# A change to a kernel

A Trainium2 kernel in raw Bass. Each change is traced through the code before it is run; then its result is given, and at the end why.

## The inputs

The reference program's inputs, by name, type and shape:

~~~text
x: float32 [16, 128, 128]
ctx_1024: float32 [16, 128, 128]
L0_xattn_Wq: float32 [16, 128, 64]
L0_xattn_Wk: float32 [16, 128, 64]
L0_xattn_Wv: float32 [16, 128, 64]
L0_xattn_Wo: float32 [1024, 128]
L0_ffn_w_gate: float32 [352, 128]
L0_ffn_w_up: float32 [352, 128]
L0_ffn_w_down: float32 [128, 352]
L1_xattn_Wq: float32 [128, 1024]
L1_xattn_Wk: float32 [128, 1024]
L1_xattn_Wv: float32 [128, 1024]
L1_xattn_Wk_ip: float32 [128, 1024]
L1_xattn_Wv_ip: float32 [128, 1024]
L1_xattn_Wo: float32 [1024, 128]
L1_xattn_bo: float32 [128]
L1_ffn_rw1: float32 [128, 512]
L1_ffn_rb1: float32 [512]
L1_ffn_rw2: float32 [512, 8]
L1_ffn_rb2: float32 [8]
L1_ffn_w1: float32 [8, 128, 512]
L1_ffn_b1: float32 [8, 512]
L1_ffn_w2: float32 [8, 512, 128]
L1_ffn_b2: float32 [8, 128]
~~~

## The kernel

This version passes the check below. Parts that the changes do not touch are left out, as marked.

~~~python
from contextlib import ExitStack
import concourse.bass as bass
from concourse import mybir
ALU = mybir.AluOpType
ACT = mybir.ActivationFunctionType
AX_X = mybir.AxisListType.X
F32 = mybir.dt.float32
F32R = mybir.dt.float32r
I32 = mybir.dt.int32
U32 = mybir.dt.uint32
P = 128
B, S, D = 16, 128, 128
H, HD = 16, 64
INNER = H * HD
PAIR = 2
GROUPS = B // PAIR
HB = 4
BLOCKS = H // HB
STEPS = BLOCKS * 2
TILES = HB * HD // P
TEXT = 77
FF = 352
FT = [(0, 128), (128, 128), (256, FF - 256)]
QB = 16
E, HID, TOPK = 8, 512, 2
KT_HID = HID // P
QUAD = 4
QUADS = B // QUAD
EPS = 1e-5
NEG = -1e30
MAGIC = 1.5 * 2.0 ** 22
EXPONENT = 0x7F800000
FFN_REST = (2 * PAIR * FF + 2 * 3 * PAIR * FF // QB + 4 * PAIR * D + 4 * FF + len(FT) * D
# ... lines 34 to 36 left out
MOE_COLS = HID + E * HID
def build_program(nc, x, ctx_in, L0_Wq, L0_Wk, L0_Wv, L0_Wo, w_gate, w_up, w_down,
                  L1_Wq, L1_Wk, L1_Wv, L1_Wk_ip, L1_Wv_ip, L1_Wo, L1_bo,
                  rw1, rb1, rw2, rb2, w1, b1, w2, b2, out):
    keep = ExitStack()
    def sem(name):
        return keep.enter_context(nc.semaphore(name))
    def sbuf(name, shape, dt=F32, mem=None):
        return (mem or keep).enter_context(nc.sbuf_tensor(name, shape, dt))
    def psum_banks(names, mem):
        return [mem.enter_context(nc.psum_tensor(n, [P, 512], F32)) for n in names]
    with keep:
        x_sb = sbuf("x_sb", [P, B, D])
        ctxT_hi = sbuf("ctxT_hi", [P, GROUPS, S, PAIR], F32R)
        ctxT_lo = sbuf("ctxT_lo", [P, GROUPS, S, PAIR], F32R)
        xnT_hi = sbuf("xnT_hi", [P, B, S], F32R)
        xnT_lo = sbuf("xnT_lo", [P, B, S], F32R)
        ident = sbuf("ident", [P, P])
        minus_half = sbuf("minus_half", [P, B])
        eps_sb = sbuf("eps_sb", [P, PAIR])
        fmean = sbuf("fmean", [P, 3, PAIR])
        fms = sbuf("fms", [P, 3, PAIR])
        frstd = sbuf("frstd", [P, 3, PAIR])
        fsq = sbuf("fsq", [P, PAIR, D])
        fz = sbuf("fz", [P, PAIR, D])
        ones_row = sbuf("ones_row", [1, P])
        iota_e = sbuf("iota_e", [P, E])
        mem = ExitStack()
        Wo = [sbuf("Wo0", [P, INNER // P, D], F32, mem), None]
        l0_hi = sbuf("l0_hi", [P, 3, INNER], F32R, mem)
        l0_lo = sbuf("l0_lo", [P, 3, INNER], F32R, mem)
        causal = sbuf("causal", [P, S], F32, mem)
        mem.close()
        moe_hi = sbuf("moe_hi", [P, MOE_COLS], F32R)
        moe_lo = sbuf("moe_lo", [P, MOE_COLS], F32R)
# ... lines 72 to 87 left out
        NQ = PAIR * FF
# ... lines 89 to 108 left out
        gates_dram = nc.dram_tensor("gates_scratch", (E, B, S), F32, kind="Internal").ap()
# ... lines 110 to 118 left out
        QT = [sbuf(f"QT{i}", [P, TILES, PAIR, S], F32, mem) for i in range(2)]
        KT = [sbuf(f"KT{i}", [P, TILES, PAIR, S], F32, mem) for i in range(2)]
        V = [sbuf(f"V{i}", [P, PAIR, HB * HD], F32, mem) for i in range(2)]
# ... lines 122 to 141 left out
        idx_f = sbuf("idx_f", [P, B, TOPK], F32, mem)
        gate_p = sbuf("gate_p", [P, 4, B], F32, mem)
        pick = sbuf("pick", [P, TOPK, B, E], F32, mem)
        gates = sbuf("gates", [P, B, E], F32, mem)
# ... lines 146 to 181 left out
            def __init__(self, eng, name):
                self.eng, self.sem, self.n = eng, sem(name), 0
            def rebase(self, n):
                self.n = n
            def mark(self, ins):
                ins.then_inc(self.sem, 1)
                self.n = self.n + 1
            def need(self):
                self.eng.wait_ge(self.sem, self.n)
            def link(self, ins):
                ins.then_inc(self.sem, 1)
                self.n = self.n + 1
                self.eng.wait_ge(self.sem, self.n)
        def wait_pos(eng, s, n):
            if not isinstance(n, int) or n > 0:
                eng.wait_ge(s, n)
        SS = {k: sem(k) for k in
              ("scores_ready", "masked", "shifted", "exp_ready", "sums_ready", "probs_ready", "pT_ready",
# ... lines 200 to 202 left out
               "tanh", "gate_read", "up", "h", "hq", "hT", "hT_copied", "down", "x_ffn", "centerC", "msC", "rstdC", "xnC",
               "tC", "hiC", "loC", "centerD", "msD", "rstdD", "xnD", "tD", "hiD", "loD")}
        NG = 2 * GROUPS
        SEGS = [[(0, S)], [(0, TEXT), (TEXT, S)]]
        def l1w(name):
            cols = slice(L1_W[name], L1_W[name] + INNER)
            return l1_hi[:, cols], l1_lo[:, cols]
        def l0w(i):
            return l0_hi[:, i, :], l0_lo[:, i, :]
        WQ = [l0w(0), l1w("Wq")]
        WK = [[l0w(1)], [l1w("Wk"), l1w("Wk_ip")]]
        WV = [[l0w(2)], [l1w("Wv"), l1w("Wv_ip")]]
        def groups_of(G, g):
            if isinstance(G, int):
                return {k: v if 0 <= v < GROUPS else None
                        for k, v in (("n", G - GROUPS + 3), ("a", G - GROUPS + 2), ("c", G - GROUPS + 1), ("d", G - GROUPS - 1))}
            return {"n": g + 3, "a": g + 2, "c": g + 1, "d": g - 1}
        def trunk(eng, step):
            for s in range(STEPS):
                step(0, 0, s, 0, 0, first=True, f=groups_of(0, 0))
            with eng.Fori(1, GROUPS - 3) as g:
                for s in range(STEPS):
                    step(g, g, s, 0, 0, f={"n": None, "a": None, "c": None, "d": None})
            for G in range(GROUPS - 3, GROUPS):
                for s in range(STEPS):
                    step(G, G, s, 0, 0, nxt=G // (GROUPS - 1), f=groups_of(G, G))
            for s in range(STEPS):
                step(GROUPS, 0, s, 1, 0, f=groups_of(GROUPS, 0))
            for s in range(STEPS):
                step(GROUPS + 1, 1, s, 1, 1, f=groups_of(GROUPS + 1, 1))
            with eng.Fori(2, GROUPS - 3) as g:
                for s in range(STEPS):
                    step(g + GROUPS, g, s, 1, 1, f=groups_of(g + GROUPS, g))
            for G in range(NG - 3, NG):
                for s in range(STEPS if G < NG - 1 else STEPS + 5):
                    f = groups_of(G if s < STEPS else NG, 0)
                    step(G, G - GROUPS, s, 1, 1, last=G == NG - 1, f=f)
        def three_pass(pe, psum, w, w_cols, act_hi, act_lo, start=True, stop=True):
            hi, lo = w
            nc.tensor.matmul(psum, lo[:, w_cols], act_hi, start=start, stop=False)
            nc.tensor.matmul(psum, hi[:, w_cols], act_lo, start=False, stop=False)
            return nc.tensor.matmul(psum, hi[:, w_cols], act_hi, start=False, stop=stop)
        def trunk_tensor(pe):
# ... lines 246 to 262 left out
            def project_v(m, G, hb, lay, last):
# ... lines 264 to 276 left out
                ins.then_inc(SS["v_ready"], 1)
            def slot(s, n, a, c, d):
                if s == 2 and c is not None:
                    pe.wait_ge(SS["hq"], c + 1)
                    if a is not None:
                        pe.wait_ge(SS["loA"], a + 1)
                    for b in range(PAIR):
                        for t, (r0, rn) in enumerate(FT):
                            ins = nc.tensor.transpose(pf[b][0:rn, t * S:(t + 1) * S], silu_h[:, b, r0:r0 + rn],
                                                      ident[:, :])
                        ins.then_inc(SS["hT"], 1)
                if s == 0 and a is not None:
                    pe.wait_ge(SS["xq"], a + 1)
                    if isinstance(a, int) and a == 0:
                        pe.wait_ge(SS["w_lo"], 2)
                        pe.wait_ge(SS["w_hi"], 3)
                    wait_pos(pe, SS["h"], a)
                    wait_pos(pe, SS["loD"], a - 3)
                    for b in range(PAIR):
                        ins = nc.tensor.transpose(pf[0][:, b * S:(b + 1) * S], fx[:, b, :], ident[:, :])
                    ins.then_inc(SS["tA"], 1)
                if s == 3 and c is not None:
                    pe.wait_ge(SS["hT_copied"], PAIR * (c + 1))
                    for b in range(PAIR):
                        for t, (r0, rn) in enumerate(FT):
                            ins = nc.tensor.matmul(pf[1][:, b * D:(b + 1) * D], hqT[0:rn, b, t, :], dnT[0:rn, t, :],
                                                   start=(t == 0), stop=(t == len(FT) - 1))
                    ins.then_inc(SS["down"], 1)
                if s in (4, 6) and a is not None:
                    i = s // 2 - 2
                    if i == 0:
                        pe.wait_ge(SS["loA"], a + 1)
                        wait_pos(pe, SS["x_ffn"], a)
                    else:
                        pe.wait_ge(SS["gate_read"], a + 1)
                        wait_pos(pe, SS["loC"], a)
                    for b in range(PAIR):
                        dst = pf[b][:, 0:FF]
                        nc.tensor.matmul(dst, fqT_lo[:, b, :], guT_hi[:, i, :], start=True, stop=False)
                        nc.tensor.matmul(dst, fqT_hi[:, b, :], guT_lo[:, i, :], start=False, stop=False)
                        ins = nc.tensor.matmul(dst, fqT_hi[:, b, :], guT_hi[:, i, :], start=False, stop=True)
                    ins.then_inc(SS["gate"] if i == 0 else SS["up"], 1)
                if s == 5 and c is not None:
                    pe.wait_ge(SS["xnC"], c + 1)
                    if a is not None:
                        pe.wait_ge(SS["gate_read"], a + 1)
                    for b in range(PAIR):
                        ins = nc.tensor.transpose(pf[1][:, b * S:(b + 1) * S], fy[:, b, :], ident[:, :])
                    ins.then_inc(SS["tC"], 1)
                if s == 7 and d is not None:
                    pe.wait_ge(SS["xnD"], d + 1)
                    if a is not None:
                        pe.wait_ge(SS["h"], a + 1)
                    wait_pos(pe, SS["loD"], d)
                    for b in range(PAIR):
                        ins = nc.tensor.transpose(pf[0][:, b * S:(b + 1) * S], fz[:, b, :], ident[:, :])
                    ins.then_inc(SS["tD"], 1)
            def step(G, g, s, lay, prev, first=False, last=False, nxt=None, f=None):
                n = G * STEPS + s
                nxt = lay if nxt is None else nxt
# ... lines 337 to 415 left out
        def trunk_scalar(act):
            def copy_q(m, hb):
                act.wait_ge(SS["q_ready"], m + 1)
                nc.scalar.activation(QT[hb % 2][:, :, :, :].rearrange("p t b s -> p (t b s)"),
                                     ps_proj[(3 * hb + 1) % 2][:, :], ACT.Copy,
                                     scale=float(HD) ** -0.5).then_inc(SS["q_copied"], 1)
            def copy_k(m, hb):
                act.wait_ge(SS["k_ready"], m + 1)
                nc.scalar.activation(KT[hb % 2][:, :, :, :],
                                     ps_proj[(3 * hb) % 2][:, :].rearrange("p (t s b) -> p t b s", t=TILES, b=PAIR),
                                     ACT.Copy).then_inc(SS["k_copied"], 1)
            def mean_square(g, which, src, name):
                act.wait_ge(SS["center" + name], g + 1)
                wait_pos(act, SS["rstd" + name], 2 * g - 1)
                for b in range(PAIR):
                    ins = nc.scalar.activation(fsq[:, b, :], src[:, b, :], ACT.Square, scale=float(D) ** -0.5,
                                               accum_out=fms[:, which, b:b + 1])
                ins.then_inc(SS["ms" + name], 1)
            def high(g, bank, name):
                act.wait_ge(SS["t" + name], g + 1)
                nc.scalar.activation(xnT_hi[:, bass.ds(g * PAIR, PAIR), :],
                                     bank[:, 0:PAIR * S].rearrange("p (b s) -> p b s", b=PAIR),
                                     ACT.Copy).then_inc(SS["hi" + name], 1)
            def early_slot(s, n, a, c, d):
# ... lines 440 to 445 left out
                if s == 6 and d is not None:
                    mean_square(d, 2, fz, "D")
            def slot(s, n, a, c, d):
                if s == 0 and a is not None:
                    act.wait_ge(SS["tA"], a + 1)
                    wait_pos(act, SS["up"], a)
                    nc.scalar.activation(fqT_hi[:, :, :].rearrange("p b s -> p (b s)"), pf[0][:, 0:PAIR * S],
                                         ACT.Copy).then_inc(SS["hiA"], 1)
                if s == 2 and c is not None:
                    for b in range(PAIR):
                        act.wait_ge(SS["hT"], PAIR * c + b + 1)
                        if b == 0:
                            wait_pos(act, SS["down"], c)
                        nc.scalar.activation(hqT[:, b, 0:2, :].rearrange("p t s -> p (t s)"),
                                             pf[b][:, 0:2 * S], ACT.Copy)
                        nc.scalar.activation(hqT[0:FT[2][1], b, 2, :], pf[b][0:FT[2][1], 2 * S:3 * S],
                                             ACT.Copy).then_inc(SS["hT_copied"], 1)
                if s == 4 and a is not None:
                    act.wait_ge(SS["gate"], a + 1)
                    wait_pos(act, SS["h"], a)
                    for b in range(PAIR):
                        ins = nc.scalar.activation(silu_h[:, b, :], pf[b][:, 0:FF], ACT.Tanh, scale=0.5)
                    ins.then_inc(SS["tanh"], 1)
                if s == 7 and d is not None:
                    high(d, pf[0], "D")
            def step(G, g, s, lay, prev, first=False, last=False, nxt=None, f=None):
                n = G * STEPS + s
                if s < STEPS:
# ... lines 474 to 478 left out
                if s < STEPS:
# ... lines 480 to 487 left out
                    nc.scalar.activation(scores[s % 4][:, :, :], scores[s % 4][:, :, :],
                                         ACT.Exp).then_inc(SS["exp_ready"], 1)
                if first:
                    weights_high(act, s)
# ... lines 492 to 515 left out
        def trunk_vector(dve):
            chain, count = Chain(dve, "t_chain"), {}
            def update_x(mr, g):
                dve.wait_ge(SS["out_ready"], mr + 1)
                wait_pos(dve, SS["x_updated"], mr)
                xs = x_sb[:, bass.ds(g * PAIR, PAIR), :]
                nc.vector.tensor_tensor(xs, ps_heads[:, 0:PAIR * D].rearrange("p (b d) -> p b d", b=PAIR), xs,
                                        ALU.add).then_inc(SS["x_updated"], 1)
            def over_keys(v, width):
                return v.rearrange("p (h a) -> p h a", a=1).broadcast_to([P, HB, width])
            def bc_d(v):
                return v.rearrange("p (b a) -> p b a", a=1).broadcast_to([P, PAIR, D])
            def bc_q(v):
                return v.rearrange("p (n a) -> p n a", a=1).broadcast_to([P, v.shape[-1], QB])
            def blocks(t, n):
                return t[:, 0:n].rearrange("p (n q) -> p n q", q=QB)
            def q_max(qs, src, n):
                chain.mark(nc.vector.tensor_reduce(qs[:, 2, 0:n // QB], src, AX_X, ALU.max,
                                                   apply_absolute_value=True))
# ... lines 535 to 542 left out
            def q_divide(qs, dst, src):
                chain.need()
                chain.mark(nc.vector.tensor_tensor(dst, src, bc_q(qs[:, 1, 0:src.shape[1]]), ALU.mult))
            def q_exponent(xn, n):
                chain.need()
                chain.mark(nc.vector.tensor_scalar(q_c[:, 0:n].bitcast(I32), xn[:, 0:n].bitcast(I32), EXPONENT,
                                                   None, ALU.bitwise_and))
            def q_magic(n):
                chain.need()
                chain.mark(nc.vector.tensor_scalar(q_c[:, 0:n], q_c[:, 0:n], 1.0, MAGIC, ALU.max, ALU.mult))
            def q_round(xn, n):
                chain.need()
                chain.mark(nc.vector.tensor_tensor(xn[:, 0:n], xn[:, 0:n], q_c[:, 0:n], ALU.add))
            def q_back(xn, n):
                chain.need()
                chain.mark(nc.vector.tensor_tensor(xn[:, 0:n], xn[:, 0:n], q_c[:, 0:n], ALU.subtract))
            def q_scaled(qs, dst, src):
                chain.need()
                return nc.vector.tensor_tensor(dst, src, bc_q(qs[:, 0, 0:src.shape[1]]), ALU.mult)
# ... lines 562 to 585 left out
            def row_sums(which, xs):
                chain.mark(nc.vector.tensor_reduce(fmean[:, which, :], xs, AX_X, ALU.add))
            def center(which, dst, xs, name):
                chain.need()
                nc.vector.scalar_tensor_tensor(out=dst[:, :, :], in0=bc_d(fmean[:, which, :]), scalar=-1.0 / D,
                                               in1=xs, op0=ALU.mult, op1=ALU.add).then_inc(SS["center" + name], 1)
            def scale_rows(g, which, dst, name):
                dve.wait_ge(SS["rstd" + name], 2 * g + 2)
                return nc.vector.tensor_tensor(dst[:, :, :], dst[:, :, :], bc_d(frstd[:, which, :]), ALU.mult)
            def low(g, bank, name):
                dve.wait_ge(SS["hi" + name], g + 1)
                nc.vector.tensor_tensor(xnT_lo[:, bass.ds(g * PAIR, PAIR), :],
                                        bank[:, 0:PAIR * S].rearrange("p (b s) -> p b s", b=PAIR),
                                        xnT_hi[:, bass.ds(g * PAIR, PAIR), :].bitcast(F32),
                                        ALU.subtract).then_inc(SS["lo" + name], 1)
            def x_of(g):
                return x_sb[:, bass.ds(g * PAIR, PAIR), :]
            NX, NH = PAIR * D, PAIR * FF
            fx_flat = fx[:, :, :].rearrange("p b d -> p (b d)")
            fxv = fx[:, :, :].rearrange("p b (n q) -> p (b n) q", q=QB)
            hv = silu_h[:, :, :].rearrange("p b (n q) -> p (b n) q", q=QB)
            def slot(s, part, n, a, c, d):
                at = (s, part)
                if n is not None:
# ... lines 610 to 675 left out
                if a is not None:
# ... lines 677 to 695 left out
                    if at == (7, 2):
                        q_divide(q_scale[1], blocks(q_xn, NH), hv)
            def step(G, g, s, lay, prev, first=False, last=False, nxt=None, f=None):
                n = G * STEPS + s
                def part(i):
                    if first and i in (1, 3) and s < 5:
                        quantise_weights(11 + 2 * s + i // 2)
                    if first and i == 0:
                        weights_low(dve, s)
                    slot(s % STEPS, i, **f)
                if s == 0:
                    if isinstance(G, int) and G == GROUPS + 1:
# ... lines 708 to 718 left out
                if s < STEPS:
# ... lines 720 to 729 left out
                    for i, (k0, k1) in enumerate(SEGS[lay]):
                        ins = nc.vector.tensor_reduce(neg_max[:, s % 4, i, :], src[:, :, k0:k1], AX_X, ALU.max,
                                                      negate=True)
                    ins.then_inc(SS["max_ready"], 1)
                part(0)
# ... lines 735 to 740 left out
                part(1)
                if s < STEPS:
                    dve.wait_ge(SS["max_ready"], n + 1)
                    for i, (k0, k1) in enumerate(SEGS[lay]):
                        ins = nc.vector.tensor_tensor(sc[:, :, k0:k1], src[:, :, k0:k1],
                                                      over_keys(neg_max[:, s % 4, i, :], k1 - k0), ALU.add)
                    ins.then_inc(SS["shifted"], 1)
                if (s >= 1 or not first) and s - 1 < STEPS:
                    dve.wait_ge(SS["sum_ready"], n)
                    nc.vector.reciprocal(rsums[:, p4, 0:len(SEGS[before]), :],
                                         sums[:, p4, 0:len(SEGS[before]), :]).then_inc(SS["sums_ready"], 1)
                part(2)
                part(3)
            setup_vector(dve, quantise_weights)
            trunk(dve, step)
            for s in (5, 6, 7):
                for i in range(4):
                    slot(s, i, None, None, None, GROUPS - 1)
        def trunk_gpsimd(pool):
            def stage(G, g, lay):
                for i, (k0, k1) in enumerate(SEGS[lay]):
                    for st, src in ((st_hi, ctxT_hi), (st_lo, ctxT_lo)):
                        ins = nc.gpsimd.tensor_copy(st[i][:, :, k0:k1],
                                                    src[:, bass.ds(g, 1), k0:k1, :].rearrange("p g s b -> p (g b) s"))
                ins.then_inc(SS["ctx_staged"], 1)
            def rstd_of(g, which, name):
                pool.wait_ge(SS["ms" + name], g + 1)
                nc.gpsimd.tensor_tensor(frstd[:, which, :], fms[:, which, :], eps_sb[:, :],
                                        ALU.add).then_inc(SS["rstd" + name], 1)
                pool.wait_ge(SS["rstd" + name], 2 * g + 1)
                nc.gpsimd.tensor_tensor(frstd[:, which, :], frstd[:, which, :], minus_half[:, 0:PAIR],
                                        ALU.pow).then_inc(SS["rstd" + name], 1)
            def slot(s, n, a, c, d):
                if s == 2 and n is not None:
                    rstd_of(n, 0, "A")
                if s == 4 and c is not None:
                    rstd_of(c, 1, "C")
                if s == 6 and d is not None:
                    rstd_of(d, 2, "D")
            def step(G, g, s, lay, prev, first=False, last=False, nxt=None, f=None):
                n = G * STEPS + s
                nxt = lay if nxt is None else nxt
                slot(s % STEPS, **f)
                if (s >= 1 or not first) and s - 1 < STEPS:
                    r = (s - 1) % 4
                    pool.wait_ge(SS["sums_ready"], n)
                    wait_pos(pool, SS["pT_ready"], n - 2)
                    for i, (k0, k1) in enumerate(SEGS[prev if s == 0 else lay]):
                        ins = nc.gpsimd.tensor_tensor(probs[(s - 1) % 2][:, :, k0:k1], scores[r][:, :, k0:k1],
                                                      rsums[:, r, i, :].rearrange("p (h a) -> p h a", a=1)
                                                      .broadcast_to([P, HB, k1 - k0]), ALU.mult)
# ... lines 792 to 797 left out
                if s == s_copy:
                    if isinstance(g, int) and g == 0:
                        pool.wait_ge(loaded, 16 * n_loads)
                        if lay == 1:
                            pool.wait_ge(SS["x_updated"], GROUPS * BLOCKS)
                    cols = bass.ds(g * per, per)
                    nc.gpsimd.tensor_copy(hi[:, cols], big_raw[:, cols]).then_inc(split, 1)
                if s == s_low:
                    cols = bass.ds(g * per, per)
                    pool.wait_ge(split, 2 * g + 1)
                    nc.gpsimd.tensor_tensor(lo[:, cols], big_raw[:, cols], hi[:, cols].bitcast(F32),
                                            ALU.subtract).then_inc(split, 1)
                if s == STEPS - 1 and not last:
                    pool.wait_ge(SS["v_ready"], (G + 1) * BLOCKS)
                    if nxt != lay:
                        for st in (st_hi, st_lo):
                            nc.gpsimd.memset(st[0][:, :, TEXT:S].bitcast(F32), 0.0)
                            nc.gpsimd.memset(st[1][:, :, 0:TEXT].bitcast(F32), 0.0)
                    stage(G + 1, 0 if nxt != lay else g + 1, nxt)
            stage(0, 0, 0)
            trunk(pool, step)
            slot(6, None, None, None, GROUPS - 1)
        MS = {k: sem(f"m_{k}") for k in
              ("rh", "r_silu", "lg", "lg_copied", "top", "exp", "gates", "gT", "gT_copied", "gT_quad", "gT_stored",
               "w2_hi", "w2_lo", "eh", "e_silu", "e_hi", "e_lo", "y", "y_gated", "y_summed", "out_ready", "x_final",
               "bias", "bias_copied", "dif")}
        RH = slice(0, HID)
        def expert_cols(e, k):
            return slice(HID + e * HID + k * P, HID + e * HID + (k + 1) * P)
        def bias_transpose(pe):
            nb = E * KT_HID + KT_HID
            pe.wait_ge(s_small, 16 * 9)
            pe.wait_ge(SS["loC"], GROUPS)
            nc.tensor.transpose(pm_y[3][:, 0:nb], bias_rows[:, :], ident[0:nb, 0:nb]).then_inc(MS["bias"], 1)
        def bias_copy(act):
            act.wait_ge(MS["bias"], 1)
            nc.scalar.activation(biasT[:, :], pm_y[3][:, 0:E * KT_HID + KT_HID],
                                 ACT.Copy).then_inc(MS["bias_copied"], 1)
        def router_tile(pe, q, k):
            if isinstance(q, int) and q == 0:
                pe.wait_ge(s_splitm, 2 * GROUPS)
                pe.wait_ge(SS["shifted"], NG * STEPS)
            wait_pos(pe, MS["r_silu"], q * KT_HID + k - 1)
            three_pass(pe, pm_h[k % 2][:, :], (moe_hi, moe_lo), slice(k * P, (k + 1) * P),
                       xnT_hi[:, bass.ds(q * QUAD, QUAD), :],
                       xnT_lo[:, bass.ds(q * QUAD, QUAD), :]).then_inc(MS["rh"], 1)
        def router_silu(act, q, k):
            if isinstance(q, int) and q == 0:
                act.wait_ge(MS["bias_copied"], 1)
            act.wait_ge(MS["rh"], q * KT_HID + k + 1)
            wait_pos(act, MS["lg"], (q - 1) * KT_HID + k + 1)
            nc.scalar.activation(hidT[k][:, :, :].rearrange("p b s -> p (b s)"), pm_h[k % 2][:, :], ACT.Silu,
                                 bias=biasT[:, E * KT_HID + k:E * KT_HID + k + 1]).then_inc(MS["r_silu"], 1)
        def moe_tensor(pe, slot):
            def router_logits(q, k):
                pe.wait_ge(MS["r_silu"], q * KT_HID + k + 1)
                if k == 0:
                    wait_pos(pe, MS["lg_copied"], q)
                for b in range(QUAD):
                    ins = nc.tensor.matmul(pm_l[:, b * E:(b + 1) * E], hidT[k][:, b, :], rw2_sb[:, k, :],
                                           start=(k == 0 and b == 0), stop=(k == KT_HID - 1), skip_group_check=True)
                ins.then_inc(MS["lg"], 1)
            pe.wait_ge(SS["x_updated"], NG * BLOCKS)
            for k in range(KT_HID):
                router_tile(pe, 1, k)
                router_logits(0, k)
            slot(7, None, None, None, GROUPS - 1)
            pe.wait_ge(SS["loD"], GROUPS)
            with pe.Fori(2, QUADS) as q:
                for k in range(KT_HID):
                    router_tile(pe, q, k)
                    router_logits(q - 1, k)
            for k in range(KT_HID):
                router_logits(QUADS - 1, k)
            def first(q, e, k):
                wait_pos(pe, MS["e_silu"], (q * E + e) * KT_HID + k - 1)
                three_pass(pe, pm_h[k % 2][:, :], (moe_hi, moe_lo), expert_cols(e, k),
                           xnT_hi[:, bass.ds(q * QUAD, QUAD), :],
                           xnT_lo[:, bass.ds(q * QUAD, QUAD), :]).then_inc(MS["eh"], 1)
            def second(q, e, k):
                pe.wait_ge(MS["e_lo"], (q * E + e) * KT_HID + k + 1)
                if isinstance(q, int) and q == 0 and k == 0:
                    pe.wait_ge(MS["w2_lo"], e + 1)
                if k == 0:
                    wait_pos(pe, MS["y_gated"], q * E + e - 3)
                hh, hl = (t[k][:, :, :].rearrange("p b s -> p (b s)") for t in (hid_hi, hid_lo))
                bank = pm_y[e % 4][:, :]
                nc.tensor.matmul(bank, w2_lo[:, e, k, :], hh, start=(k == 0), stop=False)
                nc.tensor.matmul(bank, w2_hi[:, e, k, :], hl, start=False, stop=False)
                nc.tensor.matmul(bank, w2_hi[:, e, k, :], hh, start=False,
                                 stop=(k == KT_HID - 1)).then_inc(MS["y"], 1)
            def finish(q):
# ... lines 890 to 892 left out
                for b in range(QUAD):
                    nc.tensor.matmul(pm_l[:, b * D:(b + 1) * D], accT[:, b, :], ident[:, :], start=True, stop=False)
                    ins = nc.tensor.matmul(pm_l[:, b * D:(b + 1) * D], gatesT_q[:, b * S:(b + 1) * S], b2_sb[:, :],
                                           start=False, stop=True)
                ins.then_inc(MS["out_ready"], 1)
            def gates_transpose(q):
                pe.wait_ge(MS["gates"], 1)
                wait_pos(pe, MS["gT_copied"], q)
                for b in range(QUAD):
                    ins = nc.tensor.transpose(pm_b[0:E, b * S:(b + 1) * S], gates[:, q * QUAD + b, :], ident[:, :])
                ins.then_inc(MS["gT"], 1)
            TILES_E = E * KT_HID
            FINISH = 8
            LAG = 3
            def experts(q, is_first=False):
                for i in range(TILES_E):
                    first(q, i // KT_HID, i % KT_HID)
                    j = (i - LAG) % TILES_E
                    if i >= LAG:
                        second(q, j // KT_HID, j % KT_HID)
                    elif not is_first:
                        second(q - 1, j // KT_HID, j % KT_HID)
                    if is_first and i in (8, 11, 14, 17):
                        gates_transpose((i - 8) // 3)
                    if not is_first and i == FINISH:
                        finish(q - 1)
            experts(0, True)
            with pe.Fori(1, QUADS) as q:
                experts(q)
            for j in range(TILES_E - LAG, TILES_E):
                second(QUADS - 1, j // KT_HID, j % KT_HID)
            finish(QUADS - 1)
        def moe_scalar(act, slot):
            for k in range(KT_HID):
                router_silu(act, 1, k)
            slot(7, None, None, None, GROUPS - 1)
            with act.Fori(2, QUADS) as q:
                for k in range(KT_HID):
                    router_silu(act, q, k)
            act.wait_ge(MS["lg"], QUADS * KT_HID)
            def experts(q, first=False):
                for e in range(E):
                    for k in range(KT_HID):
                        i = (q * E + e) * KT_HID + k
                        act.wait_ge(MS["eh"], i + 1)
                        wait_pos(act, MS["e_lo"], i - KT_HID + 1)
                        nc.scalar.activation(hidT[k][:, :, :].rearrange("p b s -> p (b s)"), pm_h[k % 2][:, :],
                                             ACT.Silu, bias=biasT[:, e * KT_HID + k:e * KT_HID + k + 1])\
                            .then_inc(MS["e_silu"], 1)
                        act.wait_ge(MS["e_silu"], i + 1)
                        wait_pos(act, MS["y"], i - KT_HID + 1)
                        nc.scalar.activation(hid_hi[k][:, :, :], hidT[k][:, :, :], ACT.Copy).then_inc(MS["e_hi"], 1)
                    if first and e == 0:
                        act.wait_ge(MS["dif"], 1)
                        nc.scalar.activation(gate_p[:, 1, :], gate_p[:, 0, :], ACT.Exp).then_inc(MS["exp"], 1)
                        nc.scalar.preload_act_table(ACT.Silu)
            experts(0, True)
            with act.Fori(1, QUADS) as q:
                experts(q)
        def moe_gpsimd(pool):
            pool.wait_ge(s_w2, 16)
            pool.wait_ge(SS["v_ready"], NG * BLOCKS)
            for e in range(E):
                nc.gpsimd.tensor_copy(w2_hi[:, e, :, :], w2_sb[:, e, :, :]).then_inc(MS["w2_hi"], 1)
                pool.wait_ge(MS["w2_hi"], e + 1)
                nc.gpsimd.tensor_tensor(w2_lo[:, e, :, :], w2_sb[:, e, :, :], w2_hi[:, e, :, :].bitcast(F32),
                                        ALU.subtract).then_inc(MS["w2_lo"], 1)
        def moe_vector(dve):
            with dve.Fori(0, QUADS) as q:
                dve.wait_ge(MS["lg"], (q + 1) * KT_HID)
                lq = logits[:, bass.ds(q * QUAD, QUAD), :]
                nc.vector.tensor_tensor(lq, pm_l[:, 0:QUAD * E].rearrange("p (b e) -> p b e", b=QUAD),
                                        rb2_bc[:, :].rearrange("p (a e) -> p a e", a=1).broadcast_to([P, QUAD, E]),
                                        ALU.add).then_inc(MS["lg_copied"], 1)
            dve.wait_ge(MS["lg_copied"], QUADS)
            for b in range(B):
                ins = nc.vector.max(top_val[:, b, :], logits[:, b, :])
            ins.then_inc(MS["top"], 1)
            dve.wait_ge(MS["top"], 1)
            nc.vector.tensor_tensor(gate_p[:, 0, :], top_val[:, :, 1], top_val[:, :, 0],
                                    ALU.subtract).then_inc(MS["dif"], 1)
            chain = Chain(dve, "m_chain")
            def gate_indices():
                for b in range(B):
                    ins = nc.vector.max_index(top_idx[:, b, :], top_val[:, b, :], logits[:, b, :])
                ins.then_inc(MS["top"], 1)
                dve.wait_ge(MS["top"], 2)
                nc.vector.tensor_copy(idx_f[:, :, :], top_idx[:, :, 0:TOPK]).then_inc(MS["top"], 1)
            def gate_values():
                dve.wait_ge(MS["exp"], 1)
                chain.link(nc.vector.tensor_scalar(gate_p[:, 0, :], gate_p[:, 1, :], 1.0, None, ALU.add))
                chain.link(nc.vector.reciprocal(gate_p[:, 2, :], gate_p[:, 0, :]))
                chain.link(nc.vector.tensor_tensor(gate_p[:, 3, :], gate_p[:, 1, :], gate_p[:, 2, :], ALU.mult))
                dve.wait_ge(MS["top"], 3)
                def over_e(v):
                    return v.rearrange("p (b a) -> p b a", a=1).broadcast_to([P, B, E])
                for c in range(TOPK):
                    chain.link(nc.vector.tensor_tensor(
                        pick[:, c, :, :], over_e(idx_f[:, :, c]),
                        iota_e[:, :].rearrange("p (a e) -> p a e", a=1).broadcast_to([P, B, E]), ALU.is_equal))
                    chain.link(nc.vector.tensor_tensor(pick[:, c, :, :], pick[:, c, :, :], over_e(gate_p[:, 2 + c, :]),
                                                       ALU.mult))
                nc.vector.tensor_tensor(gates[:, :, :], pick[:, 0, :, :], pick[:, 1, :, :],
                                        ALU.add).then_inc(MS["gates"], 1)
            def gates_copy(q):
                dve.wait_ge(MS["gT"], q + 1)
                nc.vector.tensor_copy(gatesT[:, q * QUAD:(q + 1) * QUAD, :].rearrange("e b s -> e (b s)"),
                                      pm_b[0:E, :]).then_inc(MS["gT_copied"], 1)
            def low(q, e, k):
                i = (q * E + e) * KT_HID + k
                dve.wait_ge(MS["e_hi"], i + 1)
                wait_pos(dve, MS["y"], i - KT_HID + 1)
                nc.vector.tensor_tensor(hid_lo[k][:, :, :], hidT[k][:, :, :], hid_hi[k][:, :, :].bitcast(F32),
                                        ALU.subtract).then_inc(MS["e_lo"], 1)
# ... lines 1007 to 1018 left out
            def add(q, e):
                dve.wait_ge(MS["y_gated"], q * E + e + 1)
                acc = accT[:, :, :].rearrange("p b s -> p (b s)")
                nc.vector.tensor_tensor(acc, acc, gated[:, :], ALU.add).then_inc(MS["y_summed"], 1)
            def quad_gates(q):
                wait_pos(dve, MS["out_ready"], q)
                nc.vector.tensor_copy(gatesT_q, gatesT[:, bass.ds(q * QUAD, QUAD), :]
                                      .rearrange("e b s -> e (b s)")).then_inc(MS["gT_quad"], 1)
            def finish(q):
                dve.wait_ge(MS["out_ready"], q + 1)
                xq = x_sb[:, bass.ds(q * QUAD, QUAD), :]
                nc.vector.tensor_tensor(xq, pm_l[:, :].rearrange("p (b d) -> p b d", b=QUAD), xq,
                                        ALU.add).then_inc(MS["x_final"], 1)
            GATE_LAG = 4
            FIRST = {0: 15, 1: 16, 2: 17, 3: 19}
            TILES_E = E * KT_HID
            def terms(q, i, first):
# ... lines 1036 to 1039 left out
                for e in range(E):
                    at = FIRST[e] if first and e in FIRST else (e + 1) * KT_HID - 1 + GATE_LAG
                    if i == at:
                        gate(q, e)
            def experts(q, first=False):
                for i in range(TILES_E):
                    low(q, i // KT_HID, i % KT_HID)
                    if first and i == 1:
                        gate_indices()
                    if first and i == 5:
                        gate_values()
                    if first and i in (9, 12, 15, 18):
                        gates_copy((i - 9) // 3)
                    if not first:
                        terms(q - 1, TILES_E + i, False)
                        if i == 0:
                            quad_gates(q - 1)
                        if i == FINISH:
                            finish(q - 1)
                    terms(q, i, first)
            FINISH = 10
            experts(0, True)
            with dve.Fori(1, QUADS) as q:
                experts(q)
            for i in range(TILES_E, TILES_E + GATE_LAG + 1):
                terms(QUADS - 1, i, False)
            quad_gates(QUADS - 1)
            finish(QUADS - 1)
        NS = {k: sem(f"norm0_{k}") for k in ("stats", "var", "rstd", "xn", "xnT", "hi", "lo")}
        norm_chain = sem("norm0_chain")
        def quad(q):
            return slice(q * QUAD, (q + 1) * QUAD)
        def setup_tensor(pe):
            pe.wait_ge(s_const, 2)
# ... lines 1074 to 1106 left out
        def weights_low(dve, s):
            if s in (3, 5):
                i = s // 2 - 1
                dve.wait_ge(SS["w_hi"], i + 1)
                nc.vector.tensor_tensor(guT_lo[:, i, :], pf[i][:, 0:FF], guT_hi[:, i, :].bitcast(F32),
                                        ALU.subtract).then_inc(SS["w_lo"], 1)
        def ctx_view(t, q):
            return t[:, q * 2:q * 2 + 2, :, :].rearrange("p g s b -> p g b s")
        def ctx_psum(q):
            return pn[2 + q][:, :].rearrange("p (g b s) -> p g b s", g=QUAD // PAIR, b=PAIR)
        def xn_psum(q):
            return pn[q % 2][:, :].rearrange("p (b s) -> p b s", b=QUAD)
        def setup_scalar(act):
            for q in range(QUADS):
# ... lines 1121 to 1127 left out
        def setup_vector(dve, quantise_weights):
            def statistics(q):
                dve.wait_ge(s_x[q], 16)
                for b in range(q * QUAD, (q + 1) * QUAD):
                    ins = nc.vector.bn_stats(stats[:, b, :], x_sb[:, b, :])
                ins.then_inc(norm_chain, 1)
                dve.wait_ge(norm_chain, 2 * q + 1)
                for b in range(q * QUAD, (q + 1) * QUAD):
                    ins = nc.vector.bn_aggr(mean_var[:, b, :], stats[:, b, :])
                ins.then_inc(norm_chain, 1)
                dve.wait_ge(norm_chain, 2 * q + 2)
                nc.vector.tensor_scalar(rstd[:, quad(q)], mean_var[:, quad(q), 1], EPS, None,
                                        ALU.add).then_inc(NS["stats"], 1)
            def normalise(q):
                dve.wait_ge(NS["rstd"], q + 1)
                wait_pos(dve, NS["xnT"], q - 1)
                for b in range(q * QUAD, (q + 1) * QUAD):
                    ins = nc.vector.tensor_scalar(xn_sb[q % 2][:, b % QUAD, :], x_sb[:, b, :], mean_var[:, b, 0:1],
                                                  rstd[:, b:b + 1], ALU.subtract, ALU.mult)
                ins.then_inc(NS["xn"], 1)
            def lows(q):
                dve.wait_ge(NS["hi"], q + 1)
                nc.vector.tensor_tensor(xnT_lo[:, quad(q), :], xn_psum(q), xnT_hi[:, quad(q), :].bitcast(F32),
                                        ALU.subtract).then_inc(NS["lo"], 1)
                dve.wait_ge(s_ctx_hi, q + 1)
                nc.vector.tensor_tensor(ctx_view(ctxT_lo, q), ctx_psum(q), ctx_view(ctxT_hi, q).bitcast(F32),
                                        ALU.subtract).then_inc(s_ctx_lo, 1)
                if q > 0:
                    dve.wait_ge(s_split0_hi, q)
                    nc.vector.tensor_tensor(l0_lo[:, q - 1, :], w_raw[q - 1][:, :],
                                            l0_hi[:, q - 1, :].bitcast(F32), ALU.subtract).then_inc(s_split0_lo, 1)
            statistics(0)
            statistics(1)
            normalise(0)
            statistics(2)
            normalise(1)
            statistics(3)
            for q, parts in enumerate(((0, 1), (2, 3, 4), (5, 6, 7), (8, 9, 10))):
                for i in parts:
                    quantise_weights(i)
                lows(q)
                if q + 2 < QUADS:
                    normalise(q + 2)
        def load_gates(sp, q, e):
            sp.dma_start(gate_bc[:, e:e + 1, :, :],
                         gates_dram[e:e + 1, bass.ds(q * QUAD, QUAD), :].rearrange("(a e) b s -> a e b s", a=1)
                         .broadcast_to([P, 1, QUAD, S])).then_inc(s_bc[e], 16)
        def store(sp, q):
            sp.wait_ge(MS["x_final"], q + 1)
            sp.dma_start(out.rearrange("b s d -> s b d")[:, bass.ds(q * QUAD, QUAD), :],
                         x_sb[:, bass.ds(q * QUAD, QUAD), :]).then_inc(s_out, 16)
        block = keep.enter_context(nc.Block())
        @block.sync
        def _(sp):
            for q in range(QUADS):
                sp.dma_start(x_sb[:, quad(q), :], x[quad(q), :, :].rearrange("b s d -> s b d")).then_inc(s_x[q], 16)
            sp.wait_ge(s_fz, 1)
            for i, w in enumerate((w_gate, w_up)):
                sp.dma_start(fw_raw[:, i, 0:2, :],
                             w[0:2 * P, :].rearrange("(t p) n -> p t n", p=P)).then_inc(s_fw[i], 16)
                sp.dma_start(fw_raw[0:FT[2][1], i, 2, :], w[2 * P:FF, :]).then_inc(s_fw[i], 16)
                sp.dma_start(ctx_sb[:, quad(i), :],
                             ctx_in[quad(i), :, :].rearrange("b s d -> s b d")).then_inc(s_ctx[i], 16)
            for q in range(2, QUADS):
                sp.dma_start(ctx_sb[:, quad(q), :],
                             ctx_in[quad(q), :, :].rearrange("b s d -> s b d")).then_inc(s_ctx[q], 16)
            sp.dma_start(dw_raw[:, :], w_down).then_inc(s_fw[2], 16)
            for i, w in enumerate((L0_Wq, L0_Wk, L0_Wv)):
                sp.dma_start(w_raw[i][:, :].rearrange("d (h e) -> d h e", h=H),
                             w.rearrange("h d e -> d h e")).then_inc(s_w0[i], 16)
            sp.dma_start(Wo[0][:, :, :], L0_Wo.rearrange("(t p) n -> p t n", p=P)).then_inc(s_small, 16)
            for name, w in (("Wq", L1_Wq), ("Wk", L1_Wk), ("Wv", L1_Wv), ("Wk_ip", L1_Wk_ip), ("Wv_ip", L1_Wv_ip)):
                sp.dma_start(big_raw[:, L1_W[name]:L1_W[name] + INNER], w).then_inc(s_big1, 16)
            sp.dma_start(Wo[1][:, :, :], L1_Wo.rearrange("(t p) n -> p t n", p=P)).then_inc(s_small, 16)
            sp.dma_start(bias_rows[0:E * KT_HID, :], b1.rearrange("e (k p) -> (e k) p", p=P)).then_inc(s_small, 16)
            sp.dma_start(bias_rows[E * KT_HID:, :], rb1.rearrange("(k p) -> k p", p=P)).then_inc(s_small, 16)
            for bb in range(PAIR):
                sp.dma_start(bo2[:, bb, :], L1_bo.rearrange("(a n) -> a n", a=1)).then_inc(s_small, 16)
            sp.dma_start(rw2_sb[:, :, :], rw2.rearrange("(k p) e -> p k e", p=P)).then_inc(s_small, 16)
            sp.dma_start(rb2_bc[:, :], rb2.rearrange("(a e) -> a e", a=1).broadcast_to([P, E])).then_inc(s_small, 16)
            sp.dma_start(b2_sb[:, :], b2).then_inc(s_small, 16)
            sp.wait_ge(s_split1, 2 * GROUPS)
            sp.dma_start(big_raw[:, 0:HID], rw1).then_inc(s_bigm, 16)
            sp.dma_start(big_raw[:, HID:MOE_COLS].rearrange("d (e n) -> d e n", e=E),
                         w1.rearrange("e d n -> d e n")).then_inc(s_bigm, 16)
            sp.wait_ge(SS["loC"], GROUPS)
            sp.dma_start(w2_sb[:, :, :, :], w2.rearrange("e (k p) n -> p e k n", p=P)).then_inc(s_w2, 16)
            for q in range(QUADS):
                sp.wait_ge(MS["gT_copied"], q + 1)
                sp.dma_start(gates_dram[:, quad(q), :], gatesT[:, quad(q), :]).then_inc(MS["gT_stored"], 16)
                if q == 0:
                    sp.wait_ge(MS["gT_stored"], 16)
                    for e in range(E):
                        load_gates(sp, 0, e)
            sp.wait_ge(MS["gT_stored"], 16 * QUADS)
            with sp.Fori(1, QUADS) as q:
                for e in range(E):
                    sp.wait_ge(MS["y_gated"], (q - 1) * E + e + 1)
                    load_gates(sp, q, e)
                store(sp, q - 1)
            store(sp, QUADS - 1)
            sp.wait_ge(s_out, 16 * QUADS)
        @block.gpsimd
        def _(pool):
            nc.gpsimd.memset(ident[:, :], 0.0).then_inc(s_const, 1)
            nc.gpsimd.memset(fw_raw[:, :, 2, :], 0.0).then_inc(s_fz, 1)
            nc.gpsimd.memset(causal[:, :], 0.0)
            nc.gpsimd.memset(minus_half[:, :], -0.5)
            nc.gpsimd.memset(eps_sb[:, :], EPS)
            nc.gpsimd.memset(ones_row[:, :], 1.0)
            pool.wait_ge(s_const, 1)
            nc.gpsimd.affine_select(out=ident[:, :], in_=ident[:, :], compare_op=ALU.not_equal, fill=1.0,
                                    base=0, pattern=[[-1, P]], channel_multiplier=1).then_inc(s_const, 1)
            pool.wait_ge(s_const, 2)
            nc.gpsimd.iota(iota_e[:, :], pattern=[[1, E]], base=0, channel_multiplier=0,
                           allow_small_or_imprecise_dtypes=True)
            nc.gpsimd.affine_select(out=causal[:, :], in_=causal[:, :], compare_op=ALU.is_ge, fill=NEG,
                                    base=0, pattern=[[-1, S]], channel_multiplier=1).then_inc(s_const, 1)
            for q in range(QUADS):
                pool.wait_ge(NS["stats"], q + 1)
                nc.gpsimd.tensor_tensor(rstd[:, quad(q)], rstd[:, quad(q)], minus_half[:, quad(q)],
                                        ALU.pow).then_inc(NS["rstd"], 1)
            pool.wait_ge(s_ctx_lo, QUADS)
            trunk_gpsimd(pool)
            moe_gpsimd(pool)
        @block.scalar
        def _(act):
            nc.scalar.preload_act_table(ACT.Exp)
            setup_scalar(act)
            moe_scalar(act, trunk_scalar(act))
        @block.tensor
        def _(pe):
            setup_tensor(pe)
            pe.wait_ge(NS["lo"], QUADS)
            pe.wait_ge(s_ctx_lo, QUADS)
            pe.wait_ge(s_split0_lo, 3)
            pe.wait_ge(s_small, 16 * 9)
            moe_tensor(pe, trunk_tensor(pe))
        @block.vector
        def _(dve):
            dve.wait_ge(s_const, 3)
            trunk_vector(dve)
            dve.wait_ge(s_small, 16 * 9)
            moe_vector(dve)
_INS = ['x', 'ctx_1024', 'L0_xattn_Wq', 'L0_xattn_Wk', 'L0_xattn_Wv', 'L0_xattn_Wo', 'L0_ffn_w_gate', 'L0_ffn_w_up',
        'L0_ffn_w_down', 'L1_xattn_Wq', 'L1_xattn_Wk', 'L1_xattn_Wv', 'L1_xattn_Wk_ip', 'L1_xattn_Wv_ip',
        'L1_xattn_Wo', 'L1_xattn_bo', 'L1_ffn_rw1', 'L1_ffn_rb1', 'L1_ffn_rw2', 'L1_ffn_rb2', 'L1_ffn_w1',
        'L1_ffn_b1', 'L1_ffn_w2', 'L1_ffn_b2']
_OUT = (B, S, D)
def kernel(**inputs):
    import numpy as _np
    import concourse.bacc as _bacc
    from concourse import mybir as _mybir
    from concourse.bass_utils import run_bass_kernel_spmd as _run
    nc = _bacc.Bacc("TRN2", target_bir_lowering=False, num_devices=1)
    arrays, args = {}, []
    for name in _INS:
        a = _np.ascontiguousarray(inputs[name])
        arrays[f"in_{name}_dram"] = a
        args.append(nc.dram_tensor(f"in_{name}_dram", a.shape, _mybir.dt.from_np(a.dtype), kind="ExternalInput").ap())
    args.append(nc.dram_tensor("out_dram", _OUT, _mybir.dt.float32, kind="ExternalOutput").ap())
    build_program(nc, *args)
    r = _run(nc, [arrays], core_ids=[0])
    return r.results[0]["out_dram"]
~~~

## The check

Each version is built for the chip and then run in the instruction-level simulator with its race detector on. The run must end, and the outputs must be finite and agree with the reference within bounds. A version can fail by a data race, a semaphore race, a deadlock, NaN or inf, wrong values, a read of memory that it has not written, or a refusal by the build. The simulator fills memory that was never written with NaN and refuses most reads of bytes that still belong to an earlier tile.

## Change 1, to the kernel above

~~~diff
--- before.py
+++ after.py
@@ -1,3 +1,4 @@
+import math
 from contextlib import ExitStack
 import concourse.bass as bass
 from concourse import mybir
@@ -53,6 +54,7 @@
         xnT_lo = sbuf("xnT_lo", [P, B, S], F32R)
         ident = sbuf("ident", [P, P])
         minus_half = sbuf("minus_half", [P, B])
+        euler = sbuf("euler", [P, B])
         eps_sb = sbuf("eps_sb", [P, PAIR])
         fmean = sbuf("fmean", [P, 3, PAIR])
         fms = sbuf("fms", [P, 3, PAIR])
@@ -861,12 +863,14 @@
             for k in range(KT_HID):
                 router_tile(pe, 1, k)
                 router_logits(0, k)
-            slot(7, None, None, None, GROUPS - 1)
-            pe.wait_ge(SS["loD"], GROUPS)
-            with pe.Fori(2, QUADS) as q:
+            for q in range(2, QUADS):
+                if q == QUADS - 1:
+                    pe.wait_ge(SS["loD"], GROUPS)
                 for k in range(KT_HID):
                     router_tile(pe, q, k)
                     router_logits(q - 1, k)
+                    if q == 2 and k == 0:
+                        slot(7, None, None, None, GROUPS - 1)
             for k in range(KT_HID):
                 router_logits(QUADS - 1, k)
             def first(q, e, k):
@@ -925,12 +929,13 @@
         def moe_scalar(act, slot):
             for k in range(KT_HID):
                 router_silu(act, 1, k)
-            slot(7, None, None, None, GROUPS - 1)
-            with act.Fori(2, QUADS) as q:
+            for q in range(2, QUADS):
                 for k in range(KT_HID):
                     router_silu(act, q, k)
+                    if q == 2 and k == 0:
+                        slot(7, None, None, None, GROUPS - 1)
             act.wait_ge(MS["lg"], QUADS * KT_HID)
-            def experts(q, first=False):
+            def experts(q):
                 for e in range(E):
                     for k in range(KT_HID):
                         i = (q * E + e) * KT_HID + k
@@ -942,11 +947,7 @@
                         act.wait_ge(MS["e_silu"], i + 1)
                         wait_pos(act, MS["y"], i - KT_HID + 1)
                         nc.scalar.activation(hid_hi[k][:, :, :], hidT[k][:, :, :], ACT.Copy).then_inc(MS["e_hi"], 1)
-                    if first and e == 0:
-                        act.wait_ge(MS["dif"], 1)
-                        nc.scalar.activation(gate_p[:, 1, :], gate_p[:, 0, :], ACT.Exp).then_inc(MS["exp"], 1)
-                        nc.scalar.preload_act_table(ACT.Silu)
-            experts(0, True)
+            experts(0)
             with act.Fori(1, QUADS) as q:
                 experts(q)
         def moe_gpsimd(pool):
@@ -957,6 +958,8 @@
                 pool.wait_ge(MS["w2_hi"], e + 1)
                 nc.gpsimd.tensor_tensor(w2_lo[:, e, :, :], w2_sb[:, e, :, :], w2_hi[:, e, :, :].bitcast(F32),
                                         ALU.subtract).then_inc(MS["w2_lo"], 1)
+            pool.wait_ge(MS["dif"], 1)
+            nc.gpsimd.tensor_tensor(gate_p[:, 1, :], euler[:, :], gate_p[:, 0, :], ALU.pow).then_inc(MS["exp"], 1)
         def moe_vector(dve):
             with dve.Fori(0, QUADS) as q:
                 dve.wait_ge(MS["lg"], (q + 1) * KT_HID)
@@ -1233,6 +1236,7 @@
             nc.gpsimd.memset(fw_raw[:, :, 2, :], 0.0).then_inc(s_fz, 1)
             nc.gpsimd.memset(causal[:, :], 0.0)
             nc.gpsimd.memset(minus_half[:, :], -0.5)
+            nc.gpsimd.memset(euler[:, :], math.e)
             nc.gpsimd.memset(eps_sb[:, :], EPS)
             nc.gpsimd.memset(ones_row[:, :], 1.0)
             pool.wait_ge(s_const, 1)
~~~

### Trace

**Step 1. The diff, hunk by hunk.**
- Import: `math` is added.
- Allocation: `euler`, [P, B] F32, 16 × 4 = 64 bytes per partition, in `keep`.
- `moe_tensor`: `slot(7, None, None, None, GROUPS - 1)` moves from before quad 2 to after `router_tile(2, 0)` and `router_logits(1, 0)`. The wait `loD >= GROUPS` moves to the start of q = 3. The Fori becomes a Python loop. It touches pf[0], pm_h, pm_l, tD, loD, rh, lg, lg_copied.
- `moe_scalar`: `slot(7, ...)` moves to after `router_silu(2, 0)`. The Fori becomes a Python loop.
- `moe_scalar.experts`: the wait on `dif`, the Exp activation that increments `exp`, and the Silu preload go.
- `moe_gpsimd`: at the end, a wait on `dif`, then a `pow` from `euler` and gate_p row 0 into row 1, incrementing `exp`.
- Pool start: memset of `euler` to `math.e`.

**Step 2. The new buffer.** Growth is 64 bytes and the full total cannot be formed from the printed lines, so no sum is made. The first reader is the new `pow`. The memset stands on the same engine, well ahead of it, with the same partitions and one writer. Both are Pool instructions in which core k serves partitions 16k to 16k+15, as the Trainium skill's GPSIMD page states. Between them come the wait `s_const >= 2` and the whole trunk. `affine_select` signals after the memset and each core does its share in turn, so the bytes are in place before the read.

**Step 3. The gate exponential.** Can Pool read row 0 too early? `gate_p[:, 0, :]` is written by the vector subtract that increments `dif`, and Pool waits `dif >= 1`. The vector engine overwrites row 0 in `gate_values` only after `dve.wait_ge(MS["exp"], 1)`, and reads row 1 after the same wait. The value e^(v1 − v0) has a positive base and a nonpositive exponent, so it is finite. All operands are SBUF, so the GPSIMD bar on PSUM is not met. This path closes in itself: `w2_lo` increments come before the `dif` wait, so the experts' `second` calls are not held by it through `w2_lo`. Removing the Exp also leaves the Silu preload without a purpose.

**Step 4. Is xnT for quad 2 ready without `loD >= 8`?** Quad 2 reads batches 8 to 11, that is groups 4 and 5, and needs loD = 6. In the last trunk group G = 15, `groups_of` gives d = 15 − 8 − 1 = 6. At s = 7 the tensor slot runs `wait_pos(pe, SS["loD"], d)`, that is loD ≥ 6. The calling line in the tensor `step` is left out, but the printed slot needs this call to produce tD for d = 6. Six increments cover groups 0 to 5. Quad 3 covers groups 6 and 7 and has its own wait of 8. No stale read here.

**Step 5. PSUM under the moved slot.** The slot writes pf[0] and the tile writes pm_h[0]. The declarations of these banks are left out. In the earlier order the slot already ran while pm_h[0] (tile (1,2)) and pm_h[1] (tile (1,3)) could still be unread, since the last wait there is r_silu ≥ 6. The move leaves an unread tile (2,0) in pm_h[0], the same kind of overlap. The sharper question is the waits that now stand ahead of the slot.

**Step 6. Tensor queue, counted.**
- `router_tile(1, 0..3)` and `router_logits(0, 0..3)` bring rh to 8 and lg to 4. `router_logits(0, 0)` has `wait_pos(..., 0)`, no wait.
- `router_tile(2, 0)` waits r_silu ≥ 2·4 + 0 − 1 = 7. The scalar engine reaches 8 through `router_silu(1, 0..3)`, whose lg waits are 1 to 4. It passes; rh becomes 9.
- `router_logits(1, 0)` waits r_silu ≥ 5, met. Then, as k == 0, `wait_pos(pe, MS["lg_copied"], q)` with q = 1: lg_copied ≥ 1.
- Only after this comes `slot(7, None, None, None, 7)`, which transposes `fz` and increments tD to 8.

**Step 7. Who raises lg_copied to 1?** The printed increment is in the Fori at the head of `moe_vector`, behind `dve.wait_ge(MS["lg"], 4)`, which is met. `moe_vector` is issued after `trunk_vector(dve)` returns. That function ends with `for s in (5, 6, 7): for i in range(4): slot(s, i, None, None, None, GROUPS - 1)`.

The lines of the vector slot for d are left out. What they contain for d = 7 can be bounded by printed ones: `low` is local to `trunk_vector`, increments loD, and the tensor engine waits loD ≥ 8. The last calls carrying d = 7 are these at s = 5, 6, 7, and the transpose for D itself belongs to slot 7. So `low(7, pf[0], "D")` is issued in this tail, before `moe_vector`. It begins with `dve.wait_ge(SS["hiD"], 8)`.

**Step 8. Who raises hiD to 8?** The scalar `slot(7)` calls `high(d, pf[0], "D")`, which waits `tD >= 8`. tD reaches 8 only in the tensor slot of step 6. The chain is therefore: tensor `router_logits(1, 0)` waits for lg_copied = 1; vector `moe_vector` stands behind `low(7)`, which waits hiD = 8; scalar `high(7)` waits tD = 8; the tensor slot stands behind `router_logits(1, 0)`. Queues issue in order and a wait holds what follows, so the circle is closed.

**Step 9. Does the scalar queue offer a way out?** Before its own slot it now runs `router_silu(2, 0)`: rh ≥ 9 is met, then `wait_pos(act, MS["lg"], (2 - 1) * 4 + 0 + 1)`, lg ≥ 5. The fifth lg is the increment of `router_logits(1, 0)`, which never issues. The scalar engine thus stops even before `high(7)`. Pool only waits for v_ready, s_w2 and then dif, and adds nothing to lg_copied, tD or hiD. In the previous order slot 7 preceded `router_logits(1, 0)` on the tensor queue and `router_silu(2, 0)` on the scalar queue, so the last D conversion could finish and release the vector engine.

**Step 10. Weighing.** The gate exponential and the `euler` buffer hold up, and quad 2 has its data. The moved slot forms a cycle among tensor, scalar and vector queues that does not depend on timing: lg_copied stays 0, lg 4, tD 7, hiD 7. No finished output would be reached. The forecast is a deadlock in the passage from the trunk to the router.

Verdict before the run: it deadlocks (chance of passing: 3 in 100).

### Result

The version deadlocked.

~~~text
DeadlockException: Deadlock detected!
simulate(): machine quiescent with 25 timeline(s) still parked — deadlock:
  Core 0: DVE waits for ACT, ACT waits for PE, PE waits for DVE.
  The program has branches, so an instruction said to be still to come may never run.
  Core 0: DVE is stuck at I-8959 (TensorTensor, kernel.py:599): hiD (Sem190) is 7 and must be >= 8. ACT I-2095 (Activation, kernel.py:438) would add 1, but comes 1 instruction after I-2093, where ACT is stuck.
  Core 0: ACT is stuck at I-2093 (Activation, kernel.py:851): m_lg (Sem194) is 4 and must be >= 5. PE I-6208 (
~~~

## Trying a fix

Steps 6 to 9 found this fault: DVE's hiD is 7 of 8, ACT's m_lg is 4 of 5; PE's part is cut. The repair must issue PE's slot before `router_logits(1, 0)` and ACT's slot before `router_silu(2, 0)`. Moving one side alone leaves a cycle.

~~~diff
--- before.py
+++ after.py
@@ -869,7 +869,7 @@
                 for k in range(KT_HID):
                     router_tile(pe, q, k)
-                    router_logits(q - 1, k)
                     if q == 2 and k == 0:
                         slot(7, None, None, None, GROUPS - 1)
+                    router_logits(q - 1, k)
             for k in range(KT_HID):
                 router_logits(QUADS - 1, k)
@@ -930,9 +930,8 @@
             for k in range(KT_HID):
                 router_silu(act, 1, k)
+            slot(7, None, None, None, GROUPS - 1)
             for q in range(2, QUADS):
                 for k in range(KT_HID):
                     router_silu(act, q, k)
-                    if q == 2 and k == 0:
-                        slot(7, None, None, None, GROUPS - 1)
             act.wait_ge(MS["lg"], QUADS * KT_HID)
             def experts(q):
~~~

`router_tile(2, 0)` needs r_silu 7, and ACT reaches 8 before its slot. PE then raises tD to 8, `high` and `low` finish, and `moe_vector` can raise lg_copied. The tile still precedes the slot: its data needs loD 6, already waited for, and pm_h[0] is likely a bank apart from pf[0]. The left-out bank declarations and the Pool `pow`, not reached before, are the remaining risks; both look small. Chance of passing: 90 in 100.

The patched version passed the check.

The run confirms that the cycle is gone in the simulator; the patched version was not run on a chip. The patch cures the fault. It keeps the tensor slot behind `router_tile(2, 0)` but gives up the scalar slot's move. No run tested either hunk alone. "The repair must issue" is too strong: the vector tail's low part, in left-out lines, could instead follow the first `lg_copied` increment. loD 6 rests on an unprinted caller.

## Why change 1 failed

A wait holds everything later on its queue, so a hand-over may not stand behind a wait that, directly or through another queue, only its own consumer can release, and only after it has taken that hand-over. Before the change, both slots preceded the quad 1 logits and `router_silu(2, 0)`, which kept the queues free. The Trainium skill's page on debugging hangs names unsatisfiable waits as a cause, so a chip would likely hang too (not run).

The trace in hindsight. The forecast was right, and steps 6 to 9 decided it. Step 9's "only" leaves out Pool's waits on `w2_hi` and, in its `slot(6, ...)` tail, on msD and rstdD, none of which alters the cycle. Step 7 inferred from left-out vector slot lines that `low(7)` is issued in the tail before `moe_vector`; the message's TensorTensor waiting on hiD confirms it. Step 4 rested on an unprinted caller of the tensor slot. Step 5 calls r_silu ≥ 6 the last wait there; it is the strictest, since `router_logits(0, 3)` waits later for r_silu ≥ 4, and the overlap that step 5 draws from it stands. The stop came before Pool's `pow` and the moved tensor slot were reached, so the first result did not test step 3 or step 5. The patched version keeps the `pow` and the tensor slot behind `router_tile(2, 0)`, and passes the simulator; the scalar slot is back before quad 2.

To carry over. When a producer's hand-over is moved later on some queues, list every wait it now stands behind and check that none needs, directly or through the waits of another queue, an increment which the consumer's queue issues only after it has taken that hand-over. Here the tensor slot could move behind `router_tile(2, 0)`, but, with the vector queue as it was, not behind `router_logits(1, 0)`, and the scalar slot could not move behind `router_silu(2, 0)`.
